# Transformer decoder layer: self-attention, cross-attention, top-two mixture-of-experts feed-forward

A Trainium2 kernel in raw Bass, and a series of changes to it. Each change is traced through the code, then its result is given.

The kernel normalises 1024 rows, runs causal self-attention and cross-attention over 6404 context keys with 16 heads, and ends with a top-two mixture of eight experts. The sync queue loads and stores, the tensor engine multiplies and transposes into eight PSUM banks, the scalar and vector engines evacuate and normalise, and the pool queue builds constants and selectors. For each attention phase `choose` picks a fast or a general path from a bound on the norms. Keys of cross attention stream through `k_ring` in five slots. In the feed-forward part the gates are transposed, spread over 128 partitions by a selector matmul and multiplied into the expert outputs; named semaphores order all of it.

## The inputs

The reference program's inputs, by name, type and shape:

~~~text
x: float32 [1, 1024, 128]
ctx_768: float32 [1, 6404, 96]
L0_attn_Wqvk: float32 [128, 384]
L0_attn_Wo: float32 [128, 128]
L0_xattn_Wq: float32 [128, 128]
L0_xattn_bq: float32 [128]
L0_xattn_Wk: float32 [96, 128]
L0_xattn_bk: float32 [128]
L0_xattn_Wv: float32 [96, 128]
L0_xattn_bv: float32 [128]
L0_xattn_Wo: float32 [128, 128]
L0_xattn_bo: float32 [128]
L0_ffn_router_w: float32 [128, 8]
L0_ffn_router_b: float32 [8]
L0_ffn_W1: float32 [8, 128, 512]
L0_ffn_b1: float32 [8, 512]
L0_ffn_W2: float32 [8, 512, 128]
L0_ffn_b2: float32 [8, 128]
~~~

## The kernel

This version passes the check below. Parts that the changes do not touch are left out, as marked.

~~~python
from contextlib import ExitStack
import concourse.bass as bass
from concourse import mybir
F32 = mybir.dt.float32
F32R = mybir.dt.float32r
BF16 = mybir.dt.bfloat16
I32 = mybir.dt.int32
U32 = mybir.dt.uint32
ACT = mybir.ActivationFunctionType
ALU = mybir.AluOpType
AX = mybir.AxisListType
SEQ, D = 1024, 128
H = 16
HD = D // H
KV, C = 6404, 96
P = 128
NBLK = SEQ // P
HALF = 512
NHALF = SEQ // HALF
KT = KV // P
TAIL = KV - KT * P
QUADS, LANES = 4, 4
ROWS = 32
COPIES = 4
PARTS = 2
Q_SIGNS = (-1.0, 1.0, -1.0, 1.0)
K_SIGNS = (-1.0, -1.0, 1.0, 1.0)
VC = HD + 1
E, FF = 8, 512
NF = FF // P
SELF_SCALE = float(D) ** -0.5
CROSS_SCALE = float(HD) ** -0.5
EPS = 1e-5
MASKED = -1e30
BOUND = 60.0
SLACK = 1.02
FINITE = 1e30
CLAMP = 10000.0
BANKS = 3
RING = 4
FFN_RING = 4
LAG = 2
CHUNK = 4
KRING = 3
CT_RING = 4
NCHUNK = -(-KV // (CHUNK * P))
PIECES = ((0, 13), (13, 26), (26, 38), (38, 50))
PIECE = 13 * P
PIECE_RING = 5
K_SELF = PIECE_RING * PIECE - QUADS * SEQ
K_SELF_PIECE = K_SELF // PIECE
SELF_BANKS = (
# ... lines 53 to 56 left out
SELF_SUMS = ((1, ((0, 0), (1, 0), (2, 0), (3, 0), (4, 0), (5, 0), (5, 1), (6, 0))),
             (0, ((7, 0), (6, 1), (8, 0), (8, 1))))
def self_plan():
    banks = [(g, r, SELF_BANKS[n]) for g in range(QUADS) for n in range(len(SELF_BANKS)) for r in range(LANES)]
    batches = []
    for g in range(QUADS):
        for half, order in SELF_SUMS:
            for i, (n, piece) in enumerate(order):
                at = (g * len(SELF_BANKS) + n) * LANES
                batches.append((g, half, i == 0, i == len(order) - 1,
                                [(at + r, SELF_BANKS[n][piece]) for r in range(LANES)]))
    return banks, batches
def cross_plan():
    banks, batches = [], []
    for g in range(QUADS):
        for half in range(NHALF):
            for t in range(KT):
                at = len(banks)
                banks += [(g, r, ((t, half, 0, HALF, 0),)) for r in range(LANES)]
                batches.append((g, half, t == 0, False, [(at + r, (t, half, 0, HALF, 0)) for r in range(LANES)]))
            batches.append((g, half, False, True, None))
    return banks, batches
PLANS = (self_plan(), cross_plan())
BATCH_LAG = (1, 0)
def n_groups(ph):
    return -(-len(PLANS[ph][0]) // BANKS)
def batch_ready(ph, n):
    places = PLANS[ph][1][n][4] or PLANS[ph][1][n - 1][4]
    return max(at for at, _ in places) // BANKS
def batches_through(ph, group):
    return 1 + max(n for n, b in enumerate(PLANS[ph][1])
                   if b[4] and any(at // BANKS <= group for at, _ in b[4]))
def unit_ends(ph):
    return [(g, half, n + 1, batch_ready(ph, n)) for n, (g, half, _, last, _) in enumerate(PLANS[ph][1]) if last]
def diagonals(group):
    banks = PLANS[0][0][group * BANKS:(group + 1) * BANKS]
    return [(b, col) for b, (_, _, pieces) in enumerate(banks) for t, half, q0, n, col in pieces
            if half * HALF + q0 == t * P]
MASKED_GROUPS = [g for g in range(n_groups(0)) if diagonals(g)]
def masks_through(group):
    return sum(g <= group for g in MASKED_GROUPS)
def piece_of(t):
    return next(n for n, (a, b) in enumerate(PIECES) if a <= t < b)
def piece_scored(load):
    g, n = divmod(load, len(PIECES))
    last = max(i for i, (gg, _, ((t, *_),)) in enumerate(PLANS[1][0]) if gg == g and piece_of(t) == n)
    return last // BANKS + 1
def decoder_layer(nc, x, ctx, wqvk, wo_s, wq, bq, wk, bk, wv, bv, wo_x, bo, rw, rb, w1, b1, w2, b2, out):
    stack = ExitStack()
    with stack:
        def sb(name, shape, dt=F32):
            return stack.enter_context(nc.sbuf_tensor(name, shape, dt))
        def sem(name):
            return stack.enter_context(nc.semaphore(name))
# ... lines 111 to 122 left out
        ctailT = sb("ctailT", [C + 1, H, TAIL])
        kparts_bc = sb("kparts_bc", [P, 2, PARTS, CHUNK * P])
        ktail = sb("ktail", [P, QUADS, TAIL])
        ktail_quads = sb("ktail_quads", [P, QUADS * (P + LANES * TAIL)], F32R)
        rest = sb("rest", [P, HALF])
        v_ctx = sb("v_ctx", [P, H, KT + 1, VC])
        v_self = sb("v_self", [P, H, NBLK, VC])
        v_gen = sb("v_gen", [P, KT + 1, VC])
        k_ring = sb("k_ring", [P, PIECE_RING * PIECE], F32R)
        k_self = k_ring[:, K_SELF:].rearrange("p (g c) -> p g c", g=QUADS)
        q_all = sb("q_all", [P, QUADS, SEQ], F32R)
        q_gen = sb("q_gen", [ROWS, P], F32R)
        k_gen = (k_ring[0:ROWS, K_SELF:K_SELF + SEQ], k_ring[0:ROWS, 0:KV])
        probs = sb("probs", [P, RING, BANKS, HALF])
        gate_rows = probs[:, 0:2, 1, :]
        hidden = probs[:, :, 0, :]
        ptail = sb("ptail", [P, SEQ])
        turned = sb("turned", [P, NHALF, HALF])
        high = turned
        wqvk_sb = sb("wqvk_sb", [D, 3 * D])
        wos_sb = sb("wos_sb", [D, D])
        wq_sb = sb("wq_sb", [D, D])
        w_quads = sb("w_quads", [D, 3, QUADS, LANES, COPIES, HD])
        wk_sb = sb("wk_sb", [C + 1, D])
        wv_sb = sb("wv_sb", [C + 1, D])
# ... lines 148 to 151 left out
        rw_sb = sb("rw_sb", [D, E])
        rb_sb = sb("rb_sb", [E, 1])
        b1_rows = sb("b1_rows", [E * NF, P])
        b1_sb = sb("b1_sb", [P, E * NF])
        b2_sb = sb("b2_sb", [E, D])
        b2T_sb = sb("b2T_sb", [D, E])
        ident = sb("ident", [P, P])
        causal = sb("causal", [P, P])
        head_rows = sb("head_rows", [P, H], BF16)
        tail_rows = sb("tail_rows", [H * TAIL, H])
        lane_rows = sb("lane_rows", [P, LANES])
        row_no = sb("row_no", [P, 1], I32)
        row_bit = sb("row_bit", [P, 2], I32)
        low = sb("low", [P, 2])
        q_sign = sb("q_sign", [P, 1])
        spread = v_self[:, :, :, :].rearrange("p h t c -> p (h t c)")[0:E, 0:E * P]\
            .rearrange("p (e q) -> p e q", e=E)
        stats = sb("stats", [P, NBLK, 6])
        mv = sb("mv", [P, NBLK, 2])
        var = sb("var", [P, NBLK])
        rstd = sb("rstd", [P, NBLK])
        newton = sb("newton", [P, NBLK])
        rden = sb("rden", [P, NHALF, HALF // 32])
        squares = probs[:, :, :, :].rearrange("p a b c -> p (a b c)").bitcast(BF16)
        sq_q, sq_k, sq_ctx = squares[:, 0:SEQ], squares[:, SEQ:2 * SEQ], squares[:, 2 * SEQ:2 * SEQ + KV]
        after_squares = (2 * SEQ + KV) // 2
        kparts_a = probs[:, :, :, :].rearrange("p a b c -> p (a b c)")\
            [:, after_squares:after_squares + PARTS * CHUNK * P].rearrange("p (i c) -> p i c", i=PARTS)
        kparts = [kparts_a, kparts_bc[:, 0], kparts_bc[:, 1]]
        norm_cols = sb("norm_cols", [P, 6])
        verdict = sb("verdict", [1, 6])
        bounded = sb("bounded", [1, 2], I32)
# ... lines 184 to 187 left out
        rden_gen = sb("rden_gen", [P, 1])
        out_gen = sb("out_gen", [P, HD])
        share = sb("share", [P, P])
        nan_flag = sb("nan_flag", [P, 1], I32)
        logits = sb("logits", [P, NBLK, E])
        top = sb("top", [P, NBLK, 8])
        top_at = sb("top_at", [P, NBLK, 8], U32)
        top_f = sb("top_f", [P, NBLK, 2])
        gates = sb("gates", [P, NBLK, 2])
        gap = sb("gap", [P, NBLK])
        gap_exp = sb("gap_exp", [P, NBLK])
        expert_no = sb("expert_no", [P, NBLK, E])
        pick = logits
        combine = top
        logitsT = attnT[0:E, :]
        combineT = attnT[0:E, :]
        yT = turned
        result = xn
        mask_wide = ptail[:, 0:SEQ - P // 2].bitcast(BF16)
        scores = stack.enter_context(nc.psum_tensor("scores", [P, 2, BANKS, HALF], F32))
        outs = stack.enter_context(nc.psum_tensor("outs", [P, NHALF, HALF], F32))
        def bank(b):
            return scores[:, b // 3, b % 3, :] if b < 6 else outs[:, b - 6, :]
        ks_dram = nc.dram_tensor("ks_parts", (H * ROWS, SEQ), F32).ap()
        qs_dram = nc.dram_tensor("qs_parts", (H * ROWS, SEQ), F32).ap()
        kc_dram = nc.dram_tensor("kc_parts", (H * ROWS, KV), F32).ap()
        qc_dram = nc.dram_tensor("qc_parts", (H * ROWS, SEQ), F32).ap()
        heads_dram = nc.dram_tensor("heads_gen", (H, SEQ, HD), F32).ap()
        s = {}
        for name in (
            "x_loaded0 x_loaded1 wself_loaded ctx_loaded0 ctx_loaded1 ctx_loaded2 ctx_loaded3 wctx_loaded wlate_loaded wffn_loaded "
            "ident_made rows_made consts_made outs_cleared ones_made low_made bq_made dve_step wself_quads wcross_quads "
            "norm_done normT_ps normT_done qkself_ps qkquad_ps qkquad_high qkquad_split vself_ps vself_done "
            "ctxT_ps ctxT_done ctailT_done kctx_ps kctx_first kctx_split vctx_ps vctx_done tail_done ktail_loaded "
            "attnT_done proj_ps resid_done qcross_ps qquad_ps qquad_high qquad_split tail_ps tail_exp "
            "b_ps b_done cb_done router_ps logitsT_done logits_ps y_scaled gap_done gap_exp_done combine_done combineT_ps combineT_done "
            "cb_ps hid_ps hid_relu hid_used yT_done y_ps out_done out_stored "
            "sq_self norms_self sq_ctx norms_ctx sq_cross norms_cross cols_done colsT_ps bounded_made "
            "pool_step spread_made kctx_stored0 kctx_stored1 kctx_stored2 ktail_made "
            "k_loaded0 k_loaded1 k_loaded2 k_loaded3 k_loaded4"
        ).split():
            s[name] = sem(name)
        L = []
        for phase in ("self", "cross"):
            L.append({n: sem(f"{phase}_{n}") for n in (
                "qk_done exp_done masked pv_batches turned0 turned1 rden0 rden1 kept").split()})
        G = [{n: sem(f"general{ph}_{n}") for n in (
            "parts kq q v mask round scored copied maxed exped tail turned_ps turned pv dve "
            "uniform nan_ps stored heads step").split()} for ph in range(2)]
        SC = [SELF_SCALE, CROSS_SCALE]
        LATE = 7 + 2 * LANES + QUADS * LANES
        keys_of = (SEQ, KV)
        chunks_of = [-(-n // HALF) for n in keys_of]
        tiles_of = (NBLK, KT)
        def choose(eng, ph, fast, general):
            eng.wait_ge(s["bounded_made"], ph + 1)
            within = eng.value_load(bounded[0:1, ph:ph + 1], min_val=0, max_val=1)
            eng.cond(within, fast, general)
        def raw(c, w=HALF):
            return probs[:, c // 3, c % 3, 0:w] if c < 3 * RING else rest[:, 0:w]
        block = stack.enter_context(nc.Block())
        @block.sync
        def _(sp):
            x_v = x[0].rearrange("(b p) d -> p b d", p=P)
            for hf in range(NHALF):
                sp.dma_start(x_sb[:, 4 * hf:4 * hf + 4, :], x_v[:, 4 * hf:4 * hf + 4, :])\
# ... lines 254 to 263 left out
            for dst, src in ((wq_sb[:, :], wq),
# ... lines 265 to 269 left out
                sp.dma_start(dst, src).then_inc(s["wlate_loaded"], 16)
            for r in range(LANES):
                rows = slice(ROWS * r, ROWS * r + ROWS)
                for dst, src in ((wos_sb, wo_s), (wox_sb, wo_x)):
                    sp.dma_start(dst[rows, :], src.rearrange("(g r d) n -> r g d n", g=QUADS, r=LANES)[r])\
                        .then_inc(s["wlate_loaded"], 16)
                for g in range(QUADS):
                    at = (LANES * g + r) * HD
                    sp.dma_start(bq_quads[rows, g:g + 1], bq[at:at + HD].unsqueeze(0).to_broadcast([COPIES, HD]))\
                        .then_inc(s["wlate_loaded"], 16)
            kc_rows = kc_dram.rearrange("(h x) c -> h x c", x=ROWS)
            for c in range(NCHUNK):
                w = min(CHUNK * P, KV - c * CHUNK * P)
                sp.wait_ge(s["kctx_split"], c + 1)
                for part in range(PARTS):
                    for copy in range(2):
                        at = (2 * part + copy) * HD
                        sp.dma_start(kc_rows[:, at:at + HD, c * CHUNK * P:c * CHUNK * P + w], kparts[c % KRING][:, part, 0:w])\
                            .then_inc(s[f"kctx_stored{c % KRING}"], 16)
            for n in range(KRING):
                sp.wait_ge(s[f"kctx_stored{n}"], 64 * len(range(n, NCHUNK, KRING)))
            def load_piece(load):
                g, n = divmod(load, len(PIECES))
                a, b = PIECES[n]
                slot = load % PIECE_RING
                sp.dma_start(k_ring[:, slot * PIECE:slot * PIECE + (b - a) * P].bitcast(F32),
                             kc_dram[g * P:(g + 1) * P, a * P:b * P]).then_inc(s[f"k_loaded{slot}"], 16)
# ... lines 297 to 300 left out
            def store_parts(ph, dram, sbuf):
                sp.dma_start(dram.rearrange("(g p) c -> p g c", p=P), sbuf.bitcast(F32)).then_inc(G[ph]["parts"], 16)
# ... lines 303 to 322 left out
            def self_scored():
                sp.wait_ge(L[0]["qk_done"], n_groups(0))
            def load_general_self():
                sp.wait_ge(s["qkquad_split"], 4 * QUADS)
                store_parts(0, ks_dram, k_self)
                store_parts(0, qs_dram, q_all[:, :, :])
                sp.wait_ge(G[0]["parts"], 32)
                general_head_loop(0, ks_dram, qs_dram)
# ... lines 331 to 337 left out
            def load_later_pieces():
                for load in range(PIECE_RING, QUADS * len(PIECES)):
                    sp.wait_ge(L[1]["qk_done"], piece_scored(load - PIECE_RING))
                    load_piece(load)
            def load_general_cross():
                for slot in range(PIECE_RING):
                    sp.wait_ge(s[f"k_loaded{slot}"], 16)
                sp.wait_ge(s["qquad_split"], 2 * QUADS)
                store_parts(1, qc_dram, q_all[:, :, :])
                sp.wait_ge(G[1]["parts"], 16)
                general_head_loop(1, kc_dram, qc_dram)
# ... lines 349 to 355 left out
        def _(pool):
            made = {}
            def after(ins, what="pool_step"):
                made[what] = made.get(what, 0) + 1
                ins.then_inc(s[what], 1)
                pool.wait_ge(s[what], made[what])
            after(pool.memset(ident[:, :], 0.0))
            after(pool.affine_select(out=ident[:, :], in_=ident[:, :], compare_op=ALU.not_equal, fill=1.0, base=0,
                               pattern=[[-1, P]], channel_multiplier=1), "ident_made")
            after(pool.iota(row_no[:, :], pattern=[[0, 1]], base=0, channel_multiplier=1), "rows_made")
            after(pool.memset(w1_region[C:C + 1, 0:CT_RING * CHUNK * P], 1.0), "ones_made")
            after(pool.memset(ctailT[C:C + 1, :, :], 1.0), "ones_made")
            after(pool.memset(v_self[:, :, :, HD], 1.0), "ones_made")
            after(pool.memset(v_ctx[:, :, 0:KT, HD], 1.0), "ones_made")
            after(pool.memset(v_ctx[:, :, KT, :], 0.0), "ones_made")
            after(pool.memset(causal[:, :], 1.0))
            after(pool.affine_select(out=causal[:, :], in_=causal[:, :], compare_op=ALU.is_ge, fill=0.0, base=0,
                               pattern=[[1, P]], channel_multiplier=-1), "consts_made")
            for t, width, n in ((head_rows, HD, H), (tail_rows, TAIL, H), (lane_rows, ROWS, LANES)):
                after(pool.memset(t[:, :], 1.0))
                after(pool.affine_select(out=t[:, :], in_=t[:, :], compare_op=ALU.is_ge, fill=0.0, base=0,
                                         pattern=[[-width, n]], channel_multiplier=1))
                after(pool.affine_select(out=t[:, :], in_=t[:, :], compare_op=ALU.is_ge, fill=0.0, base=width - 1,
                                   pattern=[[width, n]], channel_multiplier=-1), "consts_made")
            after(pool.memset(share[:, :], 1.0 / KV), "consts_made")
            after(pool.memset(ktail_quads[:, :].bitcast(F32), 0.0), "consts_made")
            for e in range(E):
                after(pool.memset(expert_no[:, :, e], float(e)), "consts_made")
            v_all = (v_self, v_ctx)
            n_v = (NBLK, KT + 1)
            def nothing_to_load():
                pool.nop()
            def load_v_general(ph):
                if ph == 0:
                    pool.memset(mask_wide, 0.0).then_inc(G[0]["tail"], 1)
                    pool.wait_ge(G[0]["tail"], 1)
                    pool.affine_select(out=mask_wide, in_=mask_wide, compare_op=ALU.is_ge, fill=MASKED, base=SEQ - P,
                                       pattern=[[-1, 2 * SEQ - P]], channel_multiplier=1).then_inc(G[0]["mask"], 1)
                    pool.wait_ge(G[0]["mask"], 1)
                with pool.Fori(0, H) as h:
                    pool.wait_ge(G[ph]["round"], h * NBLK + 1)
                    pool.tensor_copy(v_gen[:, 0:n_v[ph], :],
                                     v_all[ph][:, bass.ds(h, 1), :, :].rearrange("p a t c -> p (a t) c"))\
                        .then_inc(G[ph]["v"], 1)
                pool.wait_ge(G[ph]["round"], H * NBLK + 1)
                pool.wait_ge(G[ph]["v"], H)
            pool.wait_ge(s["vself_done"], 2)
            choose(pool, 0, nothing_to_load, lambda: load_v_general(0))
            pool.wait_ge(s["proj_ps"], 1)
            after(pool.memset(spread[:, :, :], 0.0))
            after(pool.affine_select(out=spread[:, :, :], in_=spread[:, :, :], compare_op=ALU.not_equal, fill=1.0,
                                     base=0, pattern=[[-1, E], [0, P]], channel_multiplier=1), "spread_made")
            pool.wait_ge(s["vctx_done"], NCHUNK)
            pool.wait_ge(s["tail_done"], 1)
            choose(pool, 1, nothing_to_load, lambda: load_v_general(1))
        N_CONSTS = 1 + 3 + 2 + E
        @block.scalar
        def _(act):
            def evac(dst, src, done, n=1):
                act.activation(dst, src, ACT.Copy).then_inc(done, n)
            def norm_transposed(base):
                for hf in range(NHALF):
                    act.wait_ge(s["normT_ps"], base + hf + 1)
                    evac(xnT[:, hf * HALF:(hf + 1) * HALF], bank(hf), s["normT_done"])
            def quad_weights(which, w, signs, done):
                for j in range(COPIES):
                    act.activation(w_quads[:, which, :, :, j, :], w.rearrange("p (g r d) -> p g r d", g=QUADS, r=LANES),
                                   ACT.Copy, scale=signs[j]).then_inc(done, 1)
            act.wait_ge(s["wself_loaded"], 16)
            quad_weights(0, wqvk_sb[:, 0:D], Q_SIGNS, s["wself_quads"])
            quad_weights(1, wqvk_sb[:, 2 * D:3 * D], K_SIGNS, s["wself_quads"])
# ... lines 427 to 432 left out
            for hf in range(NHALF):
                act.wait_ge(s["vself_ps"], hf + 1)
                evac(v_self[:, :, 4 * hf:4 * hf + 4, 0:HD].rearrange("p h t d -> p t h d"),
                     bank(6 + hf).rearrange("p (t h d) -> p t h d", t=4, h=H), s["vself_done"])
            for m in range(4 * QUADS):
                act.wait_ge(s["qkquad_ps"], m + 1)
                if m >= 2:
                    act.wait_ge(s["qkquad_split"], m - 1)
                evac(high[:, m % 2, :].bitcast(F32R), bank(2 + m % 4), s["qkquad_high"])
            def ctx_transposed(c):
                w = min(CHUNK * P, KV - c * CHUNK * P)
                act.wait_ge(s["ctxT_ps"], c + 1)
                evac(ctxT[0:C, c % CT_RING, 0:w], bank(c % 2)[0:C, 0:w], s["ctxT_done"])
            for c in range(min(2, NCHUNK)):
                ctx_transposed(c)
            for c in range(NCHUNK):
# ... lines 449 to 453 left out
                if c >= KRING:
                    act.wait_ge(s[f"kctx_stored{c % KRING}"], 64 * (c // KRING))
                evac(kparts[c % KRING][:, 0, 0:w].bitcast(F32R), bank(2 + c % 2)[:, 0:w], s["kctx_first"])
                act.wait_ge(s["vctx_ps"], c + 1)
                evac(v_ctx[:, :, c * CHUNK:c * CHUNK + nt, 0:HD].rearrange("p h t d -> p t h d"),
                     bank(4 + c % 2)[:, 0:nt * D].rearrange("p (t h d) -> p t h d", t=nt, h=H), s["vctx_done"])
                if c + 2 < NCHUNK:
                    ctx_transposed(c + 2)
            act.wait_ge(s["wlate_loaded"], 16 * LATE)
            quad_weights(2, wq_sb[:, :], Q_SIGNS, s["wcross_quads"])
            def exponentials(ph):
# ... lines 465 to 514 left out
            act.activation(b1_sb[:, :], bank(5)[:, 0:E * NF], ACT.Copy)
            evac(b2T_sb[:, :], bank(5)[:, E * NF:E * NF + E], s["b_done"])
            norm_transposed(4)
            for hf in range(NHALF):
# ... lines 519 to 522 left out
            for n in range(NHALF * E * NF):
                e, f = n // NF % E, n % NF
                act.wait_ge(s["hid_ps"], n + 1)
                if n >= FFN_RING:
                    act.wait_ge(s["hid_used"], n - FFN_RING + 1)
                act.activation(hidden[:, n % FFN_RING, :], bank(n % 4), ACT.Relu,
                               bias=b1_sb[:, e * NF + f:e * NF + f + 1]).then_inc(s["hid_relu"], 1)
                if n == 3:
                    act.wait_ge(s["gap_done"], 1)
                    act.activation(gap_exp[:, :], gap[:, :], ACT.Exp).then_inc(s["gap_exp_done"], 1)
                for m in ((0, 1) if n == 7 else (n // NF,) if n > 8 and n % NF == LAG else ()):
                    act.wait_ge(s["cb_ps"], m + 1)
                    if m >= 2:
                        act.wait_ge(s["y_scaled"], m - 1)
                    evac(gate_rows[:, m % 2, :], bank(4 + m % 2), s["cb_done"])
                if n == 5:
                    for hf in range(NHALF):
                        act.wait_ge(s["combineT_ps"], hf + 1)
                        evac(combineT[:, hf * HALF:(hf + 1) * HALF], bank(4 + hf)[0:E, :], s["combineT_done"])
        @block.vector
        def _(dve):
            made = {}
            def step(ins, what="dve_step"):
                made[what] = made.get(what, 0) + 1
                ins.then_inc(s[what], 1)
                dve.wait_ge(s[what], made[what])
            def stats_of(hf):
                for b in range(4 * hf, 4 * hf + 4):
                    ins = dve.bn_stats(stats[:, b, :], x_sb[:, b, :])
                step(ins)
                for b in range(4 * hf, 4 * hf + 4):
                    ins = dve.bn_aggr(mv[:, b, :], stats[:, b, :])
                step(ins)
            def normalise_rows():
                step(dve.tensor_scalar(var[:, :], mv[:, :, 1], EPS, None, ALU.add))
                step(dve.tensor_scalar(rstd[:, :].bitcast(I32), var[:, :].bitcast(I32), 1, None,
                                       ALU.logical_shift_right))
                step(dve.tensor_scalar(rstd[:, :].bitcast(I32), rstd[:, :].bitcast(I32), -1.0, float(0x5F3759DF),
                                       ALU.mult, ALU.add))
                for _ in range(4):
                    step(dve.scalar_tensor_tensor(newton[:, :], rstd[:, :], -0.5, rstd[:, :], ALU.mult, ALU.mult))
                    step(dve.tensor_tensor(newton[:, :], newton[:, :], var[:, :], ALU.mult))
                    step(dve.scalar_tensor_tensor(rstd[:, :], newton[:, :], 1.5, rstd[:, :], ALU.add, ALU.mult))
                for b in range(NBLK):
                    ins = dve.tensor_scalar(xn[:, b, :], x_sb[:, b, :], mv[:, b, 0:1], rstd[:, b:b + 1],
                                            ALU.subtract, ALU.mult)
                    if b % 4 == 3:
                        step(ins, "norm_done")
# ... lines 571 to 574 left out
            step(dve.tensor_copy(low[:, :], row_bit[:, :]), "low_made")
            step(dve.tensor_scalar(q_sign[:, :], low[:, 0:1], 2.0, -1.0, ALU.mult, ALU.add))
            for hf in range(NHALF):
                dve.wait_ge(s[f"x_loaded{hf}"], 16)
                stats_of(hf)
            normalise_rows()
            for m in range(4 * QUADS):
# ... lines 582 to 584 left out
                step(dve.scalar_tensor_tensor(dst, bank(2 + m % 4), low[:, which:which + 1], high[:, m % 2, :],
                                              ALU.mult, ALU.subtract), "qkquad_split")
            def norm_columns(src, n, at):
                dve.tensor_reduce(norm_cols[:, at:at + 1], src[:, 0:n], AX.X, ALU.max)
                step(dve.tensor_reduce(norm_cols[:, at + 1:at + 2], src[:, 0:n], AX.X, ALU.add), "cols_done")
            def judge(ph):
                limit = (BOUND / (SELF_SCALE, CROSS_SCALE)[ph]) ** 2 / SLACK
                dve.wait_ge(s["colsT_ps"], ph + 1)
                rows = bank(7)[0:1, :].rearrange("p (c n) -> p c n", c=4)
                dve.tensor_reduce(verdict[:, 0:2], rows[:, 0:2, :], AX.X, ALU.max)
                step(dve.tensor_reduce(verdict[:, 2:4], rows[:, 2:4, :], AX.X, ALU.add))
                dve.tensor_scalar(verdict[:, 4:5], verdict[:, 0:1], verdict[:, 1:2], limit, ALU.mult, ALU.is_le)
                step(dve.tensor_scalar(verdict[:, 5:6], verdict[:, 2:3], verdict[:, 3:4], FINITE, ALU.add, ALU.is_le))
                step(dve.tensor_tensor(bounded[:, ph:ph + 1], verdict[:, 4:5], verdict[:, 5:6], ALU.mult), "bounded_made")
# ... lines 599 to 665 left out
                def then(ins, n, per_round):
                    steps_in_round[0] += 1
                    ins.then_inc(G[ph]["dve"], 1)
                    dve.wait_ge(G[ph]["dve"], n * per_round + steps_in_round[0])
                stepped = [0]
                def alone(ins):
                    stepped[0] += 1
                    ins.then_inc(G[ph]["step"], 1)
                    dve.wait_ge(G[ph]["step"], stepped[0])
# ... lines 675 to 751 left out
            def heads_turned():
                for hf in range(NHALF):
                    nb = HALF // 32
                    step(dve.transpose(attnT[:, hf * HALF:(hf + 1) * HALF],
                                       heads[:, hf * nb:(hf + 1) * nb, :, :].rearrange("p c g d -> p (c g d)")), "attnT_done")
            choose(dve, 0, lambda: normalise(0), lambda: general_rows(0))
            heads_turned()
            def residual(base):
                for hf in range(NHALF):
                    dve.wait_ge(s["proj_ps"], base + hf + 1)
                    step(dve.tensor_tensor(x_sb[:, 4 * hf:4 * hf + 4, :],
                                           bank(2 + hf).rearrange("p (b d) -> p b d", d=D),
                                           x_sb[:, 4 * hf:4 * hf + 4, :], ALU.add))
                    stats_of(hf)
            residual(0)
            normalise_rows()
            dve.wait_ge(s["wlate_loaded"], 16 * LATE)
            step(dve.tensor_scalar(bq_quads[:, :], bq_quads[:, :], q_sign[:, 0:1], None, ALU.mult), "bq_made")
            for m in range(2 * QUADS):
                g, hf = m // 2, m % 2
                dve.wait_ge(s["qquad_high"], m + 1)
                step(dve.tensor_scalar(rest[:, :], bank((2, 3, 0, 1)[m % 4]), bq_quads[:, g:g + 1], low[:, 0:1],
                                       ALU.add, ALU.mult))
                step(dve.tensor_tensor(q_all[:, g, hf * HALF:(hf + 1) * HALF], rest[:, :], high[:, m % 2, :],
                                       ALU.subtract), "qquad_split")
                if m == 3:
                    dve.wait_ge(s["norms_cross"], 1)
                    norm_columns(bank(6), NBLK * H, 0)
                if m == 4:
                    dve.wait_ge(s["ktail_loaded"], 16)
                    dve.tensor_tensor(ktail_quads[:, :].rearrange("p (g x) -> p g x", g=QUADS)[:, :, 0:LANES * TAIL]
                                      .rearrange("p g (r t) -> p g r t", r=LANES),
                                      ktail[:, :, :].unsqueeze(2).to_broadcast([P, QUADS, LANES, TAIL]),
                                      lane_rows[:, :].unsqueeze(1).unsqueeze(3).to_broadcast([P, QUADS, LANES, TAIL]),
                                      ALU.mult).then_inc(s["ktail_made"], 1)
            judge(1)
            step(dve.tensor_tensor(x_sb[:, :, :], x_sb[:, :, :], bo_rows[:, :].unsqueeze(1).to_broadcast([P, NBLK, D]),
                                   ALU.add))
            choose(dve, 1, lambda: normalise(1), lambda: general_rows(1))
            heads_turned()
# ... lines 792 to 797 left out
            step(ins)
            for b in range(NBLK):
                ins = dve.max_index(top_at[:, b, :], top[:, b, :], logits[:, b, :])
            step(ins)
            dve.tensor_copy(top_f[:, :, :], top_at[:, :, 0:2])
            dve.tensor_tensor(gap[:, :], top[:, :, 1], top[:, :, 0], ALU.subtract).then_inc(s["gap_done"], 1)
            dve.wait_ge(s["gap_exp_done"], 1)
            step(dve.tensor_scalar(gates[:, :, 1], gap_exp[:, :], 1.0, None, ALU.add))
            step(dve.reciprocal(gates[:, :, 0], gates[:, :, 1]))
            step(dve.tensor_tensor(gates[:, :, 1], gap_exp[:, :], gates[:, :, 0], ALU.mult))
            for k, dst in ((0, combine), (1, pick)):
                step(dve.tensor_tensor(dst[:, :, :], expert_no[:, :, :],
                                       top_f[:, :, k:k + 1].to_broadcast([P, NBLK, E]), ALU.is_equal))
                step(dve.tensor_tensor(dst[:, :, :], dst[:, :, :],
                                       gates[:, :, k:k + 1].to_broadcast([P, NBLK, E]), ALU.mult))
            dve.tensor_tensor(combine[:, :, :], combine[:, :, :], pick[:, :, :], ALU.add).then_inc(s["combine_done"], 1)
            for m in range(NHALF * E):
                hf, e = m // E, m % E
                dve.wait_ge(s["cb_done"], m + 1)
                dve.wait_ge(s["hid_used"], (m + 1) * NF)
                dst = yT[:, hf, :] if e == 0 else rest[:, :]
                step(dve.scalar_tensor_tensor(dst, bank(6 + m % 2), b2T_sb[:, e:e + 1], gate_rows[:, m % 2, :],
                                              ALU.add, ALU.mult), "y_scaled")
                if e > 0:
                    step(dve.tensor_tensor(yT[:, hf, :], yT[:, hf, :], rest[:, :], ALU.add),
                         "yT_done" if e == E - 1 else "dve_step")
            for hf in range(NHALF):
                dve.wait_ge(s["y_ps"], hf + 1)
                dve.tensor_tensor(result[:, 4 * hf:4 * hf + 4, :], bank(hf).rearrange("p (b d) -> p b d", d=D),
                                  x_sb[:, 4 * hf:4 * hf + 4, :], ALU.add).then_inc(s["out_done"], 1)
        @block.tensor
        def _(pe):
            def transpose_norm(base):
                for b in range(NBLK):
                    if b % 4 == 0:
                        pe.wait_ge(s["norm_done"], base + b // 4 + 1)
                    mm = pe.transpose(bank(b // 4)[:, b % 4 * P:(b % 4 + 1) * P], xn[:, b, :], ident[:, :])
                    if b % 4 == 3:
                        mm.then_inc(s["normT_ps"], 1)
            def quad_weight(which, g):
                return w_quads[:, which, g, :, :, :].rearrange("p r j d -> p (r j d)")
# ... lines 839 to 860 left out
            def norms(src, tile, dst, tile_col):
                return pe.matmul(dst[:, tile_col:tile_col + H], src[:, tile:tile + P], head_rows[:, :], start=True, stop=True)
            def turn_columns(ph):
                for n, col in enumerate((0, 2, 1, 3)):
                    mm = pe.transpose(bank(7)[0:1, n * P:(n + 1) * P], norm_cols[:, col:col + 1], ident[:, :])
                mm.then_inc(s["colsT_ps"], 1)
            def transpose_ctx(c):
                if c >= 2:
                    pe.wait_ge(s["ctxT_done"], c - 1)
                for t in range(c * CHUNK, min((c + 1) * CHUNK, KT)):
                    for n, at in enumerate((0, 8, 20, 34)):
                        if t == at:
                            pe.wait_ge(s[f"ctx_loaded{n}"], 16)
                    mm = pe.transpose(bank(c % 2)[0:C, t % CHUNK * P:(t % CHUNK + 1) * P], ctx_sb[:, t, :], ident[:, :])
                if c == NCHUNK - 1:
                    at = KT * P - c * CHUNK * P
                    mm = pe.transpose(bank(c % 2)[0:C, at:at + TAIL], ctail[:, :], ident[0:TAIL, 0:TAIL])
                mm.then_inc(s["ctxT_ps"], 1)
# ... lines 879 to 1042 left out
            choose(pe, 0, lambda: attention(0), lambda: general(0))
            def project_heads(base, w_sb):
                for hf in range(NHALF):
                    pe.wait_ge(s["attnT_done"], base + hf + 1)
                    for b in range(4):
                        dst = bank(2 + hf)[:, b * D:(b + 1) * D]
                        mm = pe.matmul(dst, attnT[:, hf * HALF + b * P:hf * HALF + (b + 1) * P], w_sb[:, :],
                                       start=True, stop=True)
                    mm.then_inc(s["proj_ps"], 1)
            pe.wait_ge(s["wlate_loaded"], 16 * LATE)
            project_heads(0, wos_sb)
            transpose_norm(2)
# ... lines 1055 to 1059 left out
            def quad_queries(m):
                g, hf = m // 2, m % 2
                if m >= 4:
                    pe.wait_ge(s["qquad_split"], m - 3)
                pe.matmul(bank((2, 3, 0, 1)[m % 4]), quad_weight(2, g), xnT[:, hf * HALF:(hf + 1) * HALF],
                          start=True, stop=True).then_inc(s["qquad_ps"], 1)
# ... lines 1066 to 1083 left out
            project_heads(2, wox_sb)
            pe.transpose(bank(5)[:, 0:E * NF], b1_rows[:, :], ident[0:E * NF, 0:E * NF])
            pe.transpose(bank(5)[:, E * NF:E * NF + E], b2_sb[:, :], ident[0:E, 0:E]).then_inc(s["b_ps"], 1)
            transpose_norm(4)
            for hf in range(NHALF):
                pe.wait_ge(s["normT_done"], 4 + hf + 1)
                pe.matmul(bank(6 + hf)[0:E, :], rw_sb[:, :], xnT[:, hf * HALF:(hf + 1) * HALF],
                          start=True, stop=True).then_inc(s["router_ps"], 1)
            pe.wait_ge(s["wffn_loaded"], 32)
            pe.wait_ge(s["b_done"], 1)
            def turn_logits():
                pe.wait_ge(s["logitsT_done"], 2)
                for b in range(NBLK):
                    mm = pe.transpose(bank(5)[:, b * E:(b + 1) * E], logitsT[:, b * P:(b + 1) * P], ident[0:E, 0:E])
                mm.then_inc(s["logits_ps"], 1)
            def turn_gates():
                pe.wait_ge(s["combine_done"], 1)
                for b in range(NBLK):
                    mm = pe.transpose(bank(4 + b // 4)[0:E, b % 4 * P:(b % 4 + 1) * P], combine[:, b, :], ident[:, :])
                    if b % 4 == 3:
                        mm.then_inc(s["combineT_ps"], 1)
            def spread_gate(m):
                if m == 0:
                    pe.wait_ge(s["combineT_done"], 2)
                    pe.wait_ge(s["spread_made"], 1)
                if m >= 2:
                    pe.wait_ge(s["y_scaled"], m - 1)
                hf = m // E
                pe.matmul(bank(4 + m % 2), spread[:, m % E, :], combineT[:, hf * HALF:(hf + 1) * HALF],
                          start=True, stop=True).then_inc(s["cb_ps"], 1)
            def hidden_units(n):
                hf, e, f = n // (E * NF), n // NF % E, n % NF
                if n >= 4:
                    pe.wait_ge(s["hid_relu"], n - 3)
                pe.matmul(bank(n % 4), w1_sb[:, e, f * P:(f + 1) * P], xnT[:, hf * HALF:(hf + 1) * HALF],
                          start=True, stop=True).then_inc(s["hid_ps"], 1)
            def expert_output(n):
                m, f = n // NF, n % NF
                if f == 0:
                    if m >= 2:
                        spread_gate(m)
                    else:
                        pe.wait_ge(s["logitsT_done"], 2)
                pe.wait_ge(s["hid_relu"], n + 1)
                pe.matmul(bank(6 + m % 2), w2_sb[:, m % E, f, :], hidden[:, n % FFN_RING, :],
                          start=(f == 0), stop=(f == NF - 1)).then_inc(s["hid_used"], 1)
# ... lines 1130 to 1141 left out
            for hf in range(NHALF):
                pe.wait_ge(s["yT_done"], hf + 1)
                for b in range(4):
                    mm = pe.transpose(bank(hf)[:, b * P:(b + 1) * P], yT[:, hf, b * P:(b + 1) * P], ident[:, :])
                mm.then_inc(s["y_ps"], 1)
_NAMES = ["x", "ctx_768", "L0_attn_Wqvk", "L0_attn_Wo", "L0_xattn_Wq", "L0_xattn_bq", "L0_xattn_Wk", "L0_xattn_bk",
          "L0_xattn_Wv", "L0_xattn_bv", "L0_xattn_Wo", "L0_xattn_bo", "L0_ffn_router_w", "L0_ffn_router_b",
          "L0_ffn_W1", "L0_ffn_b1", "L0_ffn_W2", "L0_ffn_b2"]
def kernel(**inputs):
# ... lines 1151 to 1155 left out
    for name in _NAMES:
        a = np.ascontiguousarray(inputs[name])
        arrays[f"in_{name}"] = a
        args.append(nc.dram_tensor(f"in_{name}", a.shape, mybir.dt.from_np(a.dtype), kind="ExternalInput").ap())
    out = nc.dram_tensor("out", (1, SEQ, D), F32, kind="ExternalOutput").ap()
# ... lines 1161 to 1164 left out
~~~

## The check

Each version is built for the chip and then run in the instruction-level simulator with its race detector on. The run must end, and the outputs must be finite and agree with the reference within bounds. A version can fail by a data race (a PSUM bank conflict among them), a semaphore race, a deadlock, NaN or inf, wrong values, a read of memory that it has not written, or a refusal by the build. The simulator fills memory that was never written with NaN and refuses most reads of bytes that still belong to an earlier tile.

## Change 1, to the kernel above

~~~diff
--- before.py
+++ after.py
@@ -164,8 +164,10 @@
         row_bit = sb("row_bit", [P, 2], I32)
         low = sb("low", [P, 2])
         q_sign = sb("q_sign", [P, 1])
-        spread = v_self[:, :, :, :].rearrange("p h t c -> p (h t c)")[0:E, 0:E * P]\
-            .rearrange("p (e q) -> p e q", e=E)
+        spread = v_self[:, :, :, :].rearrange("p h t c -> p (h t c)")[0:PARTS * E, 0:E * P]
+        gate_parts = sb("gate_parts", [P, NBLK, PARTS, E])
+        spread_parts = k_ring[0:PARTS * E, 0:E * P]
+        gatesT = k_ring[0:PARTS * E, E * P:E * P + SEQ]
         stats = sb("stats", [P, NBLK, 6])
         mv = sb("mv", [P, NBLK, 2])
         var = sb("var", [P, NBLK])
@@ -200,7 +202,6 @@
         pick = logits
         combine = top
         logitsT = attnT[0:E, :]
-        combineT = attnT[0:E, :]
         yT = turned
         result = xn
         mask_wide = ptail[:, 0:SEQ - P // 2].bitcast(BF16)
@@ -402,12 +403,15 @@
             pool.wait_ge(s["vself_done"], 2)
             choose(pool, 0, nothing_to_load, lambda: load_v_general(0))
             pool.wait_ge(s["proj_ps"], 1)
-            after(pool.memset(spread[:, :, :], 0.0))
-            after(pool.affine_select(out=spread[:, :, :], in_=spread[:, :, :], compare_op=ALU.not_equal, fill=1.0,
-                                     base=0, pattern=[[-1, E], [0, P]], channel_multiplier=1), "spread_made")
+            after(pool.memset(spread, 0.0))
+            for part in range(PARTS):
+                after(pool.affine_select(out=spread, in_=spread, compare_op=ALU.not_equal, fill=1.0,
+                                         base=-E * part, pattern=[[-1, E], [0, P]], channel_multiplier=1))
             pool.wait_ge(s["vctx_done"], NCHUNK)
             pool.wait_ge(s["tail_done"], 1)
             choose(pool, 1, nothing_to_load, lambda: load_v_general(1))
+            pool.wait_ge(s["proj_ps"], 3)
+            after(pool.tensor_copy(spread_parts, spread), "spread_made")
         N_CONSTS = 1 + 3 + 2 + E
         @block.scalar
         def _(act):
@@ -538,7 +542,7 @@
                 if n == 5:
                     for hf in range(NHALF):
                         act.wait_ge(s["combineT_ps"], hf + 1)
-                        evac(combineT[:, hf * HALF:(hf + 1) * HALF], bank(4 + hf)[0:E, :], s["combineT_done"])
+                        evac(gatesT[:, hf * HALF:(hf + 1) * HALF], bank(4 + hf)[0:PARTS * E, :], s["combineT_done"])
         @block.vector
         def _(dve):
             made = {}
@@ -810,7 +814,10 @@
                                        top_f[:, :, k:k + 1].to_broadcast([P, NBLK, E]), ALU.is_equal))
                 step(dve.tensor_tensor(dst[:, :, :], dst[:, :, :],
                                        gates[:, :, k:k + 1].to_broadcast([P, NBLK, E]), ALU.mult))
-            dve.tensor_tensor(combine[:, :, :], combine[:, :, :], pick[:, :, :], ALU.add).then_inc(s["combine_done"], 1)
+            step(dve.tensor_tensor(combine[:, :, :], combine[:, :, :], pick[:, :, :], ALU.add))
+            step(dve.tensor_copy(gate_parts[:, :, 0, :].bitcast(F32R), combine[:, :, :]))
+            dve.tensor_tensor(gate_parts[:, :, 1, :], combine[:, :, :], gate_parts[:, :, 0, :], ALU.subtract)\
+                .then_inc(s["combine_done"], 1)
             for m in range(NHALF * E):
                 hf, e = m // E, m % E
                 dve.wait_ge(s["cb_done"], m + 1)
@@ -1109,7 +1116,7 @@
                 if m >= 2:
                     pe.wait_ge(s["y_scaled"], m - 1)
                 hf = m // E
-                pe.matmul(bank(4 + m % 2), spread[:, m % E, :], combineT[:, hf * HALF:(hf + 1) * HALF],
+                pe.matmul(bank(4 + m % 2), spread_parts[:, m % E * P:(m % E + 1) * P], gatesT[:, hf * HALF:(hf + 1) * HALF],
                           start=True, stop=True).then_inc(s["cb_ps"], 1)
             def hidden_units(n):
                 hf, e, f = n // (E * NF), n // NF % E, n % NF
~~~

The change replaces the fp32 gate-spreading operands with two-part float32r ones held in k_ring, adds a gate_parts tile for the parts, and drops combineT. Two things are to be checked: whether every row of bank(4 + hf)[0:PARTS * E, :] copied into gatesT holds what turn_gates wrote from the gate parts, and whether all reads of k_ring by cross attention are over before spread_parts and gatesT overwrite it.

At `n == 5` the scalar engine copies `bank(4 + hf)[0:PARTS * E, :]`, which is 16 rows of 512 columns. The diff leaves `turn_gates` alone: it still transposes `combine[:, b, :]` into `bank(4 + b // 4)[0:E, b % 4 * P:(b % 4 + 1) * P]`. That fills rows 0 to 7, and nothing transposes `gate_parts`. The Trainium skill's PSUM page says that bytes a matmul does not write keep their old data. Rows 8 to 15 therefore hold earlier results; columns 0 to 63 of bank 5, for instance, still carry the logits of `turn_logits`. The selector has a one at row 8 + e as well as at row e, so each spread gate is the true gate plus a stale number.

`project_heads(0, wos_sb)` brings `proj_ps` to 2, so the pool queue's wait for 3 needs `project_heads(2, wox_sb)`. That waits for `attnT_done` 3, given by the second `heads_turned()`, when cross attention has finished with `k_ring`. `gatesT` is written later still, after `combine_done`. This place holds; the stale rows scale the expert outputs by wrong gates.

Verdict: it gives wrong values.

Result: the version gave wrong values.

~~~text
output 0 (1, 1024, 128): relative error 1.805e+00 (under 2e-2 is asked for); farthest at (0, 244, 51): -18.78326988220215 for 0.16491061449050903
~~~

## Change 2, to the kernel above

~~~diff
--- before.py
+++ after.py
@@ -164,8 +164,10 @@
         row_bit = sb("row_bit", [P, 2], I32)
         low = sb("low", [P, 2])
         q_sign = sb("q_sign", [P, 1])
-        spread = v_self[:, :, :, :].rearrange("p h t c -> p (h t c)")[0:E, 0:E * P]\
-            .rearrange("p (e q) -> p e q", e=E)
+        spread = v_self[:, :, :, :].rearrange("p h t c -> p (h t c)")[0:PARTS * E, 0:E * P]
+        gate_parts = sb("gate_parts", [P, NBLK, PARTS, E])
+        spread_parts = k_ring[0:PARTS * E, 0:E * P]
+        gatesT = k_ring[0:PARTS * E, E * P:E * P + SEQ]
         stats = sb("stats", [P, NBLK, 6])
         mv = sb("mv", [P, NBLK, 2])
         var = sb("var", [P, NBLK])
@@ -200,7 +202,6 @@
         pick = logits
         combine = top
         logitsT = attnT[0:E, :]
-        combineT = attnT[0:E, :]
         yT = turned
         result = xn
         mask_wide = ptail[:, 0:SEQ - P // 2].bitcast(BF16)
@@ -402,9 +403,10 @@
             pool.wait_ge(s["vself_done"], 2)
             choose(pool, 0, nothing_to_load, lambda: load_v_general(0))
             pool.wait_ge(s["proj_ps"], 1)
-            after(pool.memset(spread[:, :, :], 0.0))
-            after(pool.affine_select(out=spread[:, :, :], in_=spread[:, :, :], compare_op=ALU.not_equal, fill=1.0,
-                                     base=0, pattern=[[-1, E], [0, P]], channel_multiplier=1), "spread_made")
+            after(pool.memset(spread, 0.0))
+            for part in range(PARTS):
+                after(pool.affine_select(out=spread, in_=spread, compare_op=ALU.not_equal, fill=1.0,
+                                         base=-E * part, pattern=[[-1, E], [0, P]], channel_multiplier=1))
             pool.wait_ge(s["vctx_done"], NCHUNK)
             pool.wait_ge(s["tail_done"], 1)
             choose(pool, 1, nothing_to_load, lambda: load_v_general(1))
@@ -538,7 +540,7 @@
                 if n == 5:
                     for hf in range(NHALF):
                         act.wait_ge(s["combineT_ps"], hf + 1)
-                        evac(combineT[:, hf * HALF:(hf + 1) * HALF], bank(4 + hf)[0:E, :], s["combineT_done"])
+                        evac(gatesT[:, hf * HALF:(hf + 1) * HALF], bank(4 + hf)[0:PARTS * E, :], s["combineT_done"])
         @block.vector
         def _(dve):
             made = {}
@@ -810,7 +812,10 @@
                                        top_f[:, :, k:k + 1].to_broadcast([P, NBLK, E]), ALU.is_equal))
                 step(dve.tensor_tensor(dst[:, :, :], dst[:, :, :],
                                        gates[:, :, k:k + 1].to_broadcast([P, NBLK, E]), ALU.mult))
-            dve.tensor_tensor(combine[:, :, :], combine[:, :, :], pick[:, :, :], ALU.add).then_inc(s["combine_done"], 1)
+            step(dve.tensor_tensor(combine[:, :, :], combine[:, :, :], pick[:, :, :], ALU.add))
+            step(dve.tensor_copy(gate_parts[:, :, 0, :].bitcast(F32R), combine[:, :, :]))
+            dve.tensor_tensor(gate_parts[:, :, 1, :], combine[:, :, :], gate_parts[:, :, 0, :], ALU.subtract)\
+                .then_inc(s["combine_done"], 1)
             for m in range(NHALF * E):
                 hf, e = m // E, m % E
                 dve.wait_ge(s["cb_done"], m + 1)
@@ -1099,7 +1104,8 @@
             def turn_gates():
                 pe.wait_ge(s["combine_done"], 1)
                 for b in range(NBLK):
-                    mm = pe.transpose(bank(4 + b // 4)[0:E, b % 4 * P:(b % 4 + 1) * P], combine[:, b, :], ident[:, :])
+                    mm = pe.transpose(bank(4 + b // 4)[0:PARTS * E, b % 4 * P:(b % 4 + 1) * P],
+                                      gate_parts[:, b, :, :].rearrange("p i e -> p (i e)"), ident[:, :])
                     if b % 4 == 3:
                         mm.then_inc(s["combineT_ps"], 1)
             def spread_gate(m):
@@ -1109,7 +1115,7 @@
                 if m >= 2:
                     pe.wait_ge(s["y_scaled"], m - 1)
                 hf = m // E
-                pe.matmul(bank(4 + m % 2), spread[:, m % E, :], combineT[:, hf * HALF:(hf + 1) * HALF],
+                pe.matmul(bank(4 + m % 2), spread_parts[:, m % E * P:(m % E + 1) * P], gatesT[:, hf * HALF:(hf + 1) * HALF],
                           start=True, stop=True).then_inc(s["cb_ps"], 1)
             def hidden_units(n):
                 hf, e, f = n // (E * NF), n // NF % E, n % NF
~~~

The change splits the gates into two parts in gate_parts, spreads them with a float32r matmul from spread_parts and gatesT in k_ring, and rewrites how the pool queue builds spread. Two things are to be checked: whether spread_made reaches 1 after the selector is in spread_parts, as spread_gate requires, and whether gatesT is written only after the last read of those bytes of k_ring.

The pool queue now builds `spread` with one memset and two passes, all through `after` without a second argument, so all three increment `pool_step`. The pass that named `"spread_made"` is gone, and no other instruction increments it: `spread_made` gets 0 increments. `spread_gate(0)` waits for `combineT_done` 2 and then at `pe.wait_ge(s["spread_made"], 1)`, which cannot pass. `cb_ps` stays 0, so the scalar engine stops at `n == 7` waiting for 1. `cb_done` stays 0, so the vector engine stops at `m` 0 and never gives `yT_done` or `out_done`. The pool queue, the only one that could free the tensor queue, has no increment left to give.

`gatesT` is columns 1024 to 2047 of `k_ring`. The scalar engine writes it after `combineT_ps`, hence after `combine_done`, which the vector engine gives after its second `heads_turned()`; cross attention is over by then, so this place holds.

A second fault is that nothing copies the selector into `spread_parts`. Its matmul stands behind the stuck wait, so the deadlock comes first.

Verdict: it deadlocks.

Result: the version deadlocked.

~~~text
DeadlockException: Deadlock detected!
simulate(): machine quiescent with 44 timeline(s) still parked — deadlock:
  core 0 I-2691: parked on SemWait { wait: SyncWait { sync_type: semaphore, id: 160, ant_name: Some("cb_ps"), wait_mode: sem_ge_imm, wait_value: Some(1), wait_reg: None }, receive_overhead_ns: 8 }
  core 0 I-2693: parked on DeviceAcquire { device: Engine { engine: Activation, component: WAIT_STAGE }, role: OTHER, parts: DeviceParts { mask: 65535, mode: 0 } }
  core 0 I-2695: parked on DeviceAcquire { device: Engine { engine: Activation, component: WAIT_STAGE }, role: OTHER, parts: DeviceParts { mask: 65535, mode: 0 } }
  core 0 I-377: parked on SemWait { wait: SyncWait { sync_type: semaphore, id: 166, ant_name: Some("out_done"), wait_mode: sem_ge_imm, wait_value: Some(1), wait_reg: None }, receive_overhead_ns: 0 }
[cut]
~~~

## Change 3, to the kernel above

~~~diff
--- before.py
+++ after.py
@@ -164,8 +164,10 @@
         row_bit = sb("row_bit", [P, 2], I32)
         low = sb("low", [P, 2])
         q_sign = sb("q_sign", [P, 1])
-        spread = v_self[:, :, :, :].rearrange("p h t c -> p (h t c)")[0:E, 0:E * P]\
-            .rearrange("p (e q) -> p e q", e=E)
+        spread = v_self[:, :, :, :].rearrange("p h t c -> p (h t c)")[0:PARTS * E, 0:E * P]
+        gate_parts = sb("gate_parts", [P, NBLK, PARTS, E])
+        spread_parts = k_ring[0:PARTS * E, 0:E * P]
+        gatesT = k_ring[0:PARTS * E, E * P:E * P + SEQ]
         stats = sb("stats", [P, NBLK, 6])
         mv = sb("mv", [P, NBLK, 2])
         var = sb("var", [P, NBLK])
@@ -200,7 +202,6 @@
         pick = logits
         combine = top
         logitsT = attnT[0:E, :]
-        combineT = attnT[0:E, :]
         yT = turned
         result = xn
         mask_wide = ptail[:, 0:SEQ - P // 2].bitcast(BF16)
@@ -402,12 +403,15 @@
             pool.wait_ge(s["vself_done"], 2)
             choose(pool, 0, nothing_to_load, lambda: load_v_general(0))
             pool.wait_ge(s["proj_ps"], 1)
-            after(pool.memset(spread[:, :, :], 0.0))
-            after(pool.affine_select(out=spread[:, :, :], in_=spread[:, :, :], compare_op=ALU.not_equal, fill=1.0,
-                                     base=0, pattern=[[-1, E], [0, P]], channel_multiplier=1), "spread_made")
+            after(pool.memset(spread, 0.0))
+            for part in range(PARTS):
+                after(pool.affine_select(out=spread, in_=spread, compare_op=ALU.not_equal, fill=1.0,
+                                         base=-E * part, pattern=[[-1, E], [0, P]], channel_multiplier=1))
             pool.wait_ge(s["vctx_done"], NCHUNK)
             pool.wait_ge(s["tail_done"], 1)
             choose(pool, 1, nothing_to_load, lambda: load_v_general(1))
+            pool.wait_ge(s["proj_ps"], 3)
+            after(pool.tensor_copy(spread_parts, spread), "spread_made")
         N_CONSTS = 1 + 3 + 2 + E
         @block.scalar
         def _(act):
@@ -538,7 +542,7 @@
                 if n == 5:
                     for hf in range(NHALF):
                         act.wait_ge(s["combineT_ps"], hf + 1)
-                        evac(combineT[:, hf * HALF:(hf + 1) * HALF], bank(4 + hf)[0:E, :], s["combineT_done"])
+                        evac(gatesT[:, hf * HALF:(hf + 1) * HALF], bank(4 + hf)[0:PARTS * E, :], s["combineT_done"])
         @block.vector
         def _(dve):
             made = {}
@@ -810,7 +814,10 @@
                                        top_f[:, :, k:k + 1].to_broadcast([P, NBLK, E]), ALU.is_equal))
                 step(dve.tensor_tensor(dst[:, :, :], dst[:, :, :],
                                        gates[:, :, k:k + 1].to_broadcast([P, NBLK, E]), ALU.mult))
-            dve.tensor_tensor(combine[:, :, :], combine[:, :, :], pick[:, :, :], ALU.add).then_inc(s["combine_done"], 1)
+            step(dve.tensor_tensor(combine[:, :, :], combine[:, :, :], pick[:, :, :], ALU.add))
+            step(dve.tensor_copy(gate_parts[:, :, 0, :].bitcast(F32R), combine[:, :, :]))
+            dve.tensor_tensor(gate_parts[:, :, 1, :], combine[:, :, :], gate_parts[:, :, 0, :], ALU.subtract)\
+                .then_inc(s["combine_done"], 1)
             for m in range(NHALF * E):
                 hf, e = m // E, m % E
                 dve.wait_ge(s["cb_done"], m + 1)
@@ -1099,7 +1106,8 @@
             def turn_gates():
                 pe.wait_ge(s["combine_done"], 1)
                 for b in range(NBLK):
-                    mm = pe.transpose(bank(4 + b // 4)[0:E, b % 4 * P:(b % 4 + 1) * P], combine[:, b, :], ident[:, :])
+                    mm = pe.transpose(bank(4 + b // 4)[0:PARTS * E, b % 4 * P:(b % 4 + 1) * P],
+                                      gate_parts[:, b, :, :].rearrange("p i e -> p (i e)"), ident[:, :])
                     if b % 4 == 3:
                         mm.then_inc(s["combineT_ps"], 1)
             def spread_gate(m):
@@ -1109,7 +1117,7 @@
                 if m >= 2:
                     pe.wait_ge(s["y_scaled"], m - 1)
                 hf = m // E
-                pe.matmul(bank(4 + m % 2), spread[:, m % E, :], combineT[:, hf * HALF:(hf + 1) * HALF],
+                pe.matmul(bank(4 + m % 2), spread_parts[:, m % E * P:(m % E + 1) * P], gatesT[:, hf * HALF:(hf + 1) * HALF],
                           start=True, stop=True).then_inc(s["cb_ps"], 1)
             def hidden_units(n):
                 hf, e, f = n // (E * NF), n // NF % E, n % NF
~~~

The change splits the gates into a rounded part and a remainder in gate_parts, and spreads them with a float32r matmul whose operands, spread_parts and gatesT, lie in k_ring. Two things are to be checked: whether cross attention on either path has finished with k_ring when spread_parts and gatesT are written, and whether turn_gates fills all PARTS * E rows that the scalar engine copies to gatesT.

`spread_parts` is columns 0 to 1023 and `gatesT` columns 1024 to 2047 of `k_ring`, both on partitions 0 to 15. `project_heads(0, wos_sb)` brings `proj_ps` to 2, so the pool queue's wait for 3 needs `project_heads(2, wox_sb)`. That waits for `attnT_done` 3, given after `choose(dve, 1, lambda: normalise(1), lambda: general_rows(1))` has run one path whole. On the fast path the heads depend on the scores of all keys, so every key piece has landed and been read. On the general path `load_general_cross` waits for the prefetched pieces before it loads any head, and the heads again depend on all the keys loaded there. `gatesT` is written after `combine_done`, later on the same vector queue. The first place holds.

The copy rounds part 0 under `step`, which waits for it; the subtraction then writes the remainder and carries `combine_done`. `turn_gates` flattens 2 parts of 8 gates to 16 columns, and four blocks of 128 fill rows 0 to 15 of each 512-column bank before `combineT_ps` rises.

The passes with base 0 and -8 put ones at rows e and 8 + e, so the matmul adds the two parts. `spread_made` reaches 1 on the copy into `spread_parts`.

Verdict: it passes the check.

Result: the version passed the check.
